# A change to a kernel

A Trainium2 kernel in raw Bass for eight cores. Each change is traced through the code before it is run; then its result is given, and at the end why.

## The inputs

From the reference program:

~~~python
kernel_name = 'mk_prb_d1_jaxref_2048_b0e0e7'
def setup_inputs(seed: int = 0):
    np.random.seed(seed)
    _w = jnp.asarray
    def _L0_attn_setup():
        import jax, jax.numpy as jnp
        import numpy as np
        key = jax.random.key(seed)
        k1, k2, k3, k4 = jax.random.split(key, 4)
        B, S, E, A = (4, 4096, 2048, 2048)
        scale = 1.0 / np.sqrt(E)
        return {'embedded': jax.random.normal(k1, (B, S, E), dtype=jnp.float32), 'Wk': jax.random.normal(k2, (A, E), dtype=jnp.float32) * scale, 'Wq': jax.random.normal(k3, (A, E), dtype=jnp.float32) * scale, 'Wv': jax.random.normal(k4, (A, E), dtype=jnp.float32) * scale}
    _L0_attn_in = _L0_attn_setup()
    def _L0_ffn_setup():
        import jax, jax.numpy as jnp
        import numpy as np
        LHS_BITS = 8
        RHS_BITS = 8
        def fake_quant(x, bits, axes):
            qmax = 2.0 ** (bits - 1) - 1.0
            amax = jnp.max(jnp.abs(x), axis=axes, keepdims=True)
            scale = jnp.where(amax > 0, amax / qmax, jnp.ones_like(amax))
            q = jnp.clip(jnp.round(x / scale), -qmax, qmax) * scale
            return x + jax.lax.stop_gradient(q - x)
        key = jax.random.key(seed)
        k1, k2, k3 = jax.random.split(key, 3)
        B, S, D, F = (4, 2048, 2048, 2048)
        x = jax.random.normal(k1, (B, S, D), dtype=jnp.float32)
        kernel = jax.random.normal(k2, (D, F), dtype=jnp.float32) * (1.0 / np.sqrt(D))
        bias = jax.random.normal(k3, (F,), dtype=jnp.float32) * 0.02
        return {'x': x, 'kernel': kernel, 'bias': bias}
    _L0_ffn_in = _L0_ffn_setup()
    _d = {
        "L0_attn_embedded": _L0_attn_in["embedded"],
        "L0_attn_Wk": _L0_attn_in["Wk"],
        "L0_attn_Wq": _L0_attn_in["Wq"],
        "L0_attn_Wv": _L0_attn_in["Wv"],
        "L0_ffn_kernel": _L0_ffn_in["kernel"],
        "L0_ffn_bias": _L0_ffn_in["bias"],
    }
    _x0 = _d["L0_attn_embedded"]
    _d["L0_attn_embedded"] = jax.random.normal(jax.random.fold_in(jax.random.key(seed), 1), (4, 4096, 2048), dtype=_x0.dtype)
    del _x0
    return _d
~~~

## The kernel

This version passes the check below. Parts that the changes do not touch are left out, as marked.

~~~python
import math
import numpy as np
from contextlib import ExitStack
import concourse.bass as bass
import concourse.mybir as mybir
from concourse.bass_utils import run_bass_kernel_spmd
F32 = mybir.dt.float32
BF16 = mybir.dt.bfloat16
AF = mybir.ActivationFunctionType
ALU = mybir.AluOpType
AX = mybir.AxisListType
S = 4096
E = 2048
NCH = E // 128
NT = S // 256
NG = NT // 4
RSQ = 1.0 / math.sqrt(E)
MAGIC = 12582912.0
NEGBIG = -1.0e30
LOWEST = -3.0e38
KB = 256
CONST_W = 1232
POOL_W = CONST_W + 203 * KB
ORDER = [("D", 0), ("D", 1), ("F", 0), ("H", 0), ("F", 1), ("D", 2), ("H", 1), ("F", 2), ("D", 3), ("H", 2),
         ("F", 3), ("H", 3)]
P_PLACES = {("D", 1): (0, range(4, 10), (8,)), ("H", 0): (1, range(1, 15), (8,)),
            ("H", 1): (2, range(4, 15), (5, 11)), ("H", 2): (3, range(5, 15), (4, 9, 14))}
PIECES = [(0, 1), (1, 1), (2, 2), (4, 2), (6, 2), (8, 2), (10, 2), (12, 2), (14, 2)]
B_BANKS = (0, 1, 2, 3, 6, 7)
class Names:
    pass
class Mem:
    def __init__(self, pool_h, ps_h):
        self.f = pool_h.ap()
        self.b = pool_h.bitcast(BF16).ap()
        self.ps = ps_h.ap()
        self.psb = ps_h.bitcast(BF16).ap()
        self.off = 0
        self.base = {"X": CONST_W, "Q": CONST_W + 64 * KB, "R": CONST_W + 128 * KB}
    def const(self, n):
        o = self.off
        self.off = o + (n + 3) // 4 * 4
        assert self.off <= CONST_W
        return self.f[:, o:o + n]
    def f32(self, region, kb, n):
        o = self.base[region] + kb * KB
        return self.f[:, o:o + n]
    def bf16(self, region, kb, n):
        o = 2 * (self.base[region] + kb * KB)
        return self.b[:, o:o + n]
    def bank(self, b, n=512):
        return self.ps[:, 512 * b:512 * b + n]
    def bankb(self, b, n=1024):
        return self.psb[:, 1024 * b:1024 * b + n]
def buffers(m):
# ... lines 56 to 59 left out
    v.identb = m.b[:, 2 * o:2 * o + 128]
    v.srow = m.const(NT)
# ... lines 62 to 71 left out
    v.scales = [m.const(4), m.const(4)]
    v.rcb = [m.const(256), m.const(256)]
# ... lines 74 to 80 left out
    v.m = [m.bf16("X", 4 * e, E) for e in range(16)]
    v.x = [m.f32("R", 32 + 8 * k, E) for k in range(3)]
    v.xnb = [m.bf16("R", 56 + 4 * k, E) for k in range(2)]
    v.nxb = [m.bf16("R", 64 + 4 * k, E) for k in range(2)]
    v.xnT = [m.bf16("R", 16 * k, 4 * E) for k in range(2)]
    v.fk = [m.f32("R", 32 + 16 * k, 2 * E) for k in range(2)]
    v.scb = m.f32("R", 64, E)
    v.stage = [m.bf16("R", 72 + k, 512) for k in range(3)]
    v.nk = m.bf16("Q", 0, 16 * E)
    v.bqb = m.f32("R", 32, E)
    v.nxl = [m.bf16("R", 8 * k, 2 * E) for k in range(2)]
    v.y = [m.f32("R", 40 + 8 * k, E) for k in range(2)]
    v.nyb = [m.bf16("R", 56 + 4 * k, E) for k in range(2)]
    v.xo = [m.f32("X", 32 + 8 * k, E) for k in range(2)]
    v.xob = [m.bf16("X", 48 + 4 * k, E) for k in range(2)]
    v.xoT = m.bf16("X", 56, 2 * E)
# ... lines 97 to 105 left out
def semaphores(sem):
    s = Names()
    s.ident = sem("ident_loaded")
    s.identb = sem("identb_loaded")
# ... lines 110 to 114 left out
    s.xnT = [sem("xnT%d_loaded" % k) for k in range(2)]
    s.fk = [sem("fk%d_loaded" % k) for k in range(2)]
    s.bias = sem("bias_loaded")
    s.rows = sem("rows_bounced")
    s.nxl = [sem("nx%d_loaded" % k) for k in range(2)]
    s.xo = [sem("xother%d_loaded" % k) for k in range(2)]
    s.xoT = sem("xnT_other_loaded")
    s.masks = sem("masks_loaded")
    s.ring = [sem("ring%d_loaded" % k) for k in range(4)]
    s.ringw = [sem("ring%d_wv_loaded" % k) for k in range(4)]
    s.qp = [sem("qp%d_loaded" % k) for k in range(2)]
    s.xf = [sem("xin%d_loaded" % k) for k in range(4)]
    s.ny = [sem("nyin%d_loaded" % k) for k in range(2)]
    s.st = [sem("stage%d_stored" % k) for k in range(3)]
    s.xns = [sem("xn%d_stored" % k) for k in range(2)]
    s.nxs = [sem("nx%d_stored" % k) for k in range(2)]
    s.xto = sem("xnT_own_stored")
    s.xtx = sem("xnT_other_stored")
    s.nys = [sem("ny%d_stored" % k) for k in range(2)]
# ... lines 134 to 136 left out
    s.pB = sem("pe_q_jobs")
    s.pC = sem("pe_ffn_jobs")
    s.pD = sem("pe_score_jobs")
    s.pE = sem("pe_p_transposed")
    s.pF = sem("pe_pv_items")
    s.pH = sem("pe_out_jobs")
    s.pmx = sem("pe_max_transposed")
    s.aM = sem("act_m_evicted")
    s.aQ = sem("act_q_evicted")
    s.asd = sem("act_root")
    s.axn = sem("act_xn_cast")
    s.anx = sem("act_nx_cast")
    s.ank = sem("act_nk_cast")
    s.aon = sem("act_other_normalised")
    s.any = sem("act_ny_cast")
    s.aexp = sem("act_exp")
# ... lines 153 to 161 left out
    s.dsc = sem("dve_scales")
# ... lines 163 to 173 left out
def score_jobs(G):
    return [(b, j) for b in range(2 * G + 2) for j in range(4) if b <= 2 * G or j >= 2]
def score_jobs_before(G):
    return sum(len(score_jobs(g)) for g in range(G))
def p_groups(G):
    return [(j, b) for j in range(4) for b in range(2 * G + 1 + j // 2)]
def p_groups_before(G):
    return sum(len(p_groups(g)) for g in range(G))
def half_block(G, j, b):
    return j % 2 == 0 and b == 2 * G + j // 2
def home(G, b):
    return b + 2 if G == 1 else b
def exps(G, j):
    last = 2 * G + j // 2
    if j % 2:
        return [(0, last + 1, False)]
    return ([(0, last, False)] if last else []) + [(last, 1, True)]
def exps_until(G, j):
    n = sum(len(exps(g, i)) for g in range(G) for i in range(4))
    return n + sum(len(exps(G, i)) for i in range(j + 1))
def pv_items(G):
    nb = 2 * G + 2
    return [(es, b, min(4, nb - b)) for es in range(4) for b in range(0, nb, 4)]
def pv_items_before(G):
    return sum(len(pv_items(g)) for g in range(G))
def ring_items(s):
    items = []
    released = [None] * 4
    uses = {}
    def add(stage, G, part, done):
        r = len(items)
        z = (0, 1, 2, 0, 1, 3)[r] if r < 6 else (2, 0, 1, 3)[(r - 6) % 4]
        loaded = (s.ringw if stage == "H" else s.ring)[z]
        uses[(stage == "H", z)] = uses.get((stage == "H", z), 0) + 1
        items.append((stage, G, part, z, loaded, 32 * uses[(stage == "H", z)], released[z]))
        released[z] = done
    for stage, G in ORDER:
        if stage == "D":
            jobs = score_jobs(G)
            for b in range(2 * G + 2):
                done = 1 + max(i for i, job in enumerate(jobs) if job[0] == b)
                add("D", G, b, (s.pD, score_jobs_before(G) + done))
        elif stage == "F":
            for i, part in enumerate(pv_items(G)):
                add("F", G, part, (s.pF, pv_items_before(G) + i + 1))
        else:
            for a in range(4):
                add("H", G, a, (s.pH, 16 * G + 4 * a + 4))
    return items
def p_places(stage, G):
    if (stage, G) not in P_PLACES:
        return {}, None
    Ge, jobs, chunks = P_PLACES[(stage, G)]
    spots = [(i, c) for i in jobs for c in chunks]
    n = len(p_groups(Ge))
    assert len(spots) >= n
    return {spot: k for k, spot in enumerate(spots[:n])}, Ge
def pv_copied(s, G, c):
    return (s.dF, c + 1) if G == 0 else (s.aF, 16 * (G - 1) + c + 1)
def job_banks():
    jobs, slabs, nxt = {}, {}, 0
    for stage, G in ORDER:
        if stage == "F":
            first = 4 if last < 4 else 0
            for es in range(4):
                slabs[(G, es)] = (first + 4 * es) % 8
            nxt = 0 if slabs[(G, 3)] == 4 else 4
        else:
            for i in range(len(score_jobs(G)) if stage == "D" else 16):
                jobs[(stage, G, i)] = last = nxt
                nxt = (nxt + 1) % 6
    return jobs, slabs
def build_nc():
    nc = bass.Bass("TRN2", target_bir_lowering=False)
    d = Names()
    d.xo = nc.dram_tensor("xo", [NT, 128, E], F32, kind="ExternalInput").ap()
    d.xx = nc.dram_tensor("xx", [NT, 128, E], F32, kind="ExternalInput").ap()
    d.wq0 = nc.dram_tensor("wq0", [128, 16, 1024], F32, kind="ExternalInput").ap()
    d.wq1 = nc.dram_tensor("wq1", [8, 128, 16, 128], F32, kind="ExternalInput").ap()
    d.wk = nc.dram_tensor("wk", [4, 128, 16, 512], F32, kind="ExternalInput").ap()
    d.wv = nc.dram_tensor("wv", [4, 128, 16, 512], F32, kind="ExternalInput").ap()
    d.fker = nc.dram_tensor("fker", [8, 128, 16, 256], F32, kind="ExternalInput").ap()
    d.fbias = nc.dram_tensor("fbias", [1, E], F32, kind="ExternalInput").ap()
    d.masks = nc.dram_tensor("masks", [128, 768], F32, kind="ExternalInput").ap()
    d.ident = nc.dram_tensor("ident", [128, 128], F32, kind="ExternalInput").ap()
    d.out = nc.dram_tensor("out", [NT, 128, E], F32, kind="ExternalOutput").ap()
    d.xnS = nc.dram_tensor("xnS", [S, E], BF16, kind="Internal").ap()
    d.xnTo = nc.dram_tensor("xnTo", [8, 128, 16, 256], BF16, kind="Internal").ap()
    d.xnTx = nc.dram_tensor("xnTx", [8, 128, 16, 256], BF16, kind="Internal").ap()
    d.qpS = nc.dram_tensor("qpS", [4, 128, 16, 512], BF16, kind="Internal").ap()
    d.nxS = nc.dram_tensor("nxS", [NT * 128, E], BF16, kind="Internal").ap()
    d.nyS = nc.dram_tensor("nyS", [NT, 128, E], BF16, kind="Internal").ap()
    d.rowS = nc.dram_tensor("rowS", [2, 8, 2, 128], F32, kind="Internal").ap()
    with ExitStack() as es:
        pool_h = es.enter_context(nc.sbuf_tensor("pool", [128, POOL_W], F32))
        ps_h = es.enter_context(nc.psum_tensor("pspool", [128, 4096], F32))
        m = Mem(pool_h, ps_h)
        u = buffers(m)
        s = semaphores(lambda name: es.enter_context(nc.semaphore(name)))
# ... lines 273 to 276 left out
            def _(e):
                sync_program(e, d, u, s)
            @block.gpsimd
            def _(e):
                gpsimd_program(e, d, u, s)
            @block.tensor
            def _(e):
                tensor_program(e, m, u, s)
            @block.scalar
            def _(e):
                scalar_program(e, d, m, u, s)
            @block.vector
            def _(e):
                vector_program(e, m, u, s)
    return nc
def chunk3(ap, k):
    return ap.rearrange("p (c k) -> p c k", k=k)
def chunk3(ap, k):
    return ap.rearrange("p (c k) -> p c k", k=k)
def ring_load(q, d, u, item):
    stage, G, part, z, loaded, _, released = item
    dst = u.ring[z]
    if released:
        q.wait_ge(released[0], released[1])
    if stage == "D":
        d3 = chunk3(dst, 512)
        q.dma_start(out=d3[:, :, 0:256], in_=d.xnTo[part]).then_inc(loaded, 16)
        q.dma_start(out=d3[:, :, 256:512], in_=d.xnTx[part]).then_inc(loaded, 16)
    elif stage == "F":
        es, b, nb = part
        for h in range(2):
            rows = d.xnS[512 * b + 256 * nb * h:512 * b + 256 * nb * (h + 1), 512 * es:512 * es + 512]
            q.dma_start(out=chunk3(dst[:, 1024 * nb * h:1024 * nb * (h + 1)], 512),
                        in_=rows.rearrange("(k p) e -> p k e", p=128)).then_inc(loaded, 16)
    else:
        for h in range(2):
            q.dma_start(out=chunk3(dst[:, 4096 * h:4096 * h + 4096], 512),
                        in_=d.wv[part, :, 8 * h:8 * h + 8, :]).then_inc(loaded, 16)
def sync_program(q, d, u, s):
    q.dma_start(out=u.identf, in_=d.ident).then_inc(s.ident, 16)
    def load_xnT(G):
        for k in range(2):
            q.wait_ge(s.xns[k], 16 * (2 * G + 2))
        for b in (2 * G, 2 * G + 1):
            for c in range(NCH):
                q.dma_start(out=u.xnT[G % 2][:, 512 * c + 256 * (b % 2):512 * c + 256 * (b % 2) + 256],
                            in_=d.xnS[512 * b:512 * b + 256, 128 * c:128 * c + 128],
                            transpose=True).then_inc(s.xnT[G % 2], 16)
    def store_xnT(G):
        q.wait_ge(s.xnT[G % 2], 512 * (G // 2 + 1))
        for b in (2 * G, 2 * G + 1):
            q.dma_start(out=d.xnTo[b], in_=chunk3(u.xnT[G % 2], 512)[:, :, 256 * (b % 2):256 * (b % 2) + 256]
                        ).then_inc(s.xto, 16)
    def load_nx(k):
        for c in range(NCH):
            q.dma_start(out=u.nxl[k % 2][:, 256 * c:256 * c + 256],
                        in_=d.nxS[256 * k:256 * k + 256, 128 * c:128 * c + 128],
                        transpose=True).then_inc(s.nxl[k % 2], 16)
    def load_other(k):
        for z in range(2):
            q.wait_ge(s.xns[z], 16 * (NT // 2 + k + 1))
        if k:
            q.wait_ge(s.xtx, 16 * k)
        for c in range(NCH):
            q.dma_start(out=u.xoT[:, 256 * c:256 * c + 256],
                        in_=d.xnS[512 * k + 256:512 * k + 512, 128 * c:128 * c + 128],
                        transpose=True).then_inc(s.xoT, 16)
    def load_qp(G):
        q.dma_start(out=u.qo[G % 2], in_=d.qpS[G].rearrange("p c k -> p (c k)")).then_inc(s.qp[G % 2], 16)
    q.wait_ge(s.pA, 48)
    load_xnT(0)
    store_xnT(0)
    q.wait_ge(s.pA, 64)
    load_xnT(1)
    store_xnT(1)
    for G in (2, 3):
        q.wait_ge(s.pB, 16 * (G - 1))
        q.wait_ge(s.xto, 32 * (G - 1))
        load_xnT(G)
        store_xnT(G)
    items = ring_items(s)
    q.wait_ge(s.pB, 48)
    q.wait_ge(s.xto, 96)
    for k in range(2):
        q.wait_ge(s.nxs[k], 128)
    load_nx(0)
    load_nx(1)
    q.wait_ge(s.pB, 64)
    for k in range(3):
        q.wait_ge(s.st[k], 16 * ((63 - k) // 3 + 1))
    q.dma_start(out=u.masks, in_=d.masks).then_inc(s.masks, 16)
    q.wait_ge(s.xto, 128)
    load_qp(0)
    for k in range(NT // 2):
        if k + 2 < NT // 2:
            q.wait_ge(s.pC, 8 * (k + 1))
            load_nx(k + 2)
        load_other(k)
        if k == 5:
            q.wait_ge(s.xtx, 32)
            ring_load(q, d, u, items[0])
            ring_load(q, d, u, items[1])
    q.wait_ge(s.aon, NT)
    ring_load(q, d, u, items[2])
    q.wait_ge(s.pC, 64)
    load_qp(1)
    q.wait_ge(s.xtx, 128)
    for r in range(3, len(items)):
        stage, G, part = items[r][0:3]
        if stage == "D" and part == 0 and G >= 2:
            q.wait_ge(s.pH, 16 * (G - 1))
            load_qp(G)
        if stage != "H":
# ... lines 390 to 394 left out
def gpsimd_program(g, d, u, s):
    def load_wq(e):
        g.dma_start(out=chunk3(u.wq[e], 128), in_=d.wq1[e]).then_inc(s.wq[e], 16)
    def load_wk(q):
        g.dma_start(out=chunk3(u.wk[q % 2], 512), in_=d.wk[q]).then_inc(s.wk[q - 1], 16)
    def load_x(n):
        if n >= 3:
            g.wait_ge(s.anx, n - 2)
        g.dma_start(out=u.x[n % 3], in_=d.xo[n]).then_inc(s.x[n % 3], 16)
    for z, (c, n) in enumerate(PIECES):
        g.dma_start(out=chunk3(u.wk[0][:, 512 * c:512 * (c + n)], 512), in_=d.wk[0, :, c:c + n, :]
                    ).then_inc(s.wk0[z], 16)
        g.dma_start(out=chunk3(u.wq0[:, 1024 * c:1024 * (c + n)], 1024), in_=d.wq0[:, c:c + n, :]
                    ).then_inc(s.wq0[z], 16)
    load_wq(0)
    load_wq(1)
    load_x(0)
    for e in range(2, 8):
        load_wq(e)
    load_wk(1)
    load_x(1)
    load_x(2)
    g.dma_start(out=u.identb, in_=d.ident).then_inc(s.identb, 16)
    g.wait_ge(s.pA, 16)
    load_wk(2)
    for n in range(3, 7):
        load_x(n)
    g.wait_ge(s.pA, 32)
    load_wk(3)
    for n in range(7, NT):
        load_x(n)
    def load_fk(z):
        g.dma_start(out=chunk3(u.fk[z % 2], 256), in_=d.fker[z]).then_inc(s.fk[z % 2], 16)
    g.wait_ge(s.anx, NT)
    load_fk(0)
    for k in range(2):
        g.wait_ge(s.xns[k], 128)
        g.wait_ge(s.nxs[k], 128)
    load_fk(1)
    for z in range(8):
        g.wait_ge(s.dsc, z + 1)
        for t in range(2):
            g.dma_start(out=d.rowS[t, z].rearrange("h p -> p h"), in_=u.scales[z % 2][:, 2 * t:2 * t + 2],
                        allow_slow_non_contiguous=True).then_inc(s.rows, 16)
        g.wait_ge(s.rows, 64 * z + 32)
        for t, dst in ((0, u.scb[:, 256 * z:256 * z + 256]), (1, u.rcb[z % 2])):
            g.dma_start(out=dst, in_=d.rowS[t, z:z + 1].rearrange("o h p -> o (h p)").partition_broadcast(128)
                        ).then_inc(s.rows, 16)
        if 1 <= z and z + 1 < 8:
            g.wait_ge(s.ank, z)
            load_fk(z + 1)
    g.wait_ge(s.ank, 7)
    g.dma_start(out=u.bqb, in_=d.fbias.partition_broadcast(128)).then_inc(s.bias, 16)
    def load_other(n):
        g.dma_start(out=u.xo[n % 2], in_=d.xx[n]).then_inc(s.xo[n % 2], 16)
    g.wait_ge(s.pB, 64)
    load_other(0)
    load_other(1)
# ... lines 453 to 460 left out
    def rows(t, z):
        return t[4 * (z // 4):4 * (z // 4) + 4, :, 512 * (z % 4):512 * (z % 4) + 512].rearrange("j p k -> p j k")
    def load_xf(t):
        g.dma_start(out=chunk3(u.xf[t % 4], 512), in_=rows(d.xo, t)).then_inc(s.xf[t % 4], 16)
    def load_ny(t):
        g.dma_start(out=chunk3(u.ny[t % 2], 512), in_=rows(d.nyS, t)).then_inc(s.ny[t % 2], 16)
# ... lines 467 to 487 left out
    for k in range(4):
        g.wait_ge(s.out[k], 64 if k < 3 else 48)
def tensor_program(t, m, u, s):
    copied = [None] * 8
    def bank_free(b):
        if copied[b]:
            t.wait_ge(copied[b][0], copied[b][1])
    for z, (c0, n) in enumerate(PIECES):
        t.wait_ge(s.wk0[z], 16)
        t.wait_ge(s.wq0[z], 16)
        for c in range(c0, c0 + n):
# ... lines 499 to 502 left out
                    p.then_inc(s.pA, 1)
                    copied[e] = (s.aM, e + 1)
    for i in range(8, 64):
        q, e, b = i // 16, i % 16, i % 8
        bank_free(b)
        if q == 0:
            t.wait_ge(s.wq[e - 8], 16)
# ... lines 510 to 514 left out
            p = t.matmul(m.bank(b), lhs, u.wk[q % 2][:, 512 * c:512 * c + 512], start=c == 0, stop=c == NCH - 1)
        p.then_inc(s.pA, 1)
        copied[b] = (s.aM, i + 1)
    for i in range(64):
        G, e, b = i // 16, i % 16, B_BANKS[i % 6]
        bank_free(b)
        if e == 0:
            t.wait_ge(s.xnT[G % 2], 512 * (G // 2 + 1))
        for c in range(NCH):
            if i == 0 and c == NCH - 1:
                t.wait_ge(s.aM, 64)
            p = t.matmul(m.bank(b), u.m[c][:, 128 * e:128 * e + 128], u.xnT[G % 2][:, 512 * c:512 * c + 512],
                         start=c == 0, stop=c == NCH - 1)
        p.then_inc(s.pB, 1)
        copied[b] = (s.aQ, i + 1)
        if i % 6 == 0 and 6 <= i <= 48:
            z = i // 6 - 1
            if z == 0:
                t.wait_ge(s.ident, 16)
# ... lines 534 to 539 left out
            copied[4 + z % 2] = (s.drd, z + 1)
    t.wait_ge(s.ank, 8)
    for i in range(64):
        n, f, b = i // 4, i % 4, i % 8
        bank_free(b)
        if f == 0 and n % 2 == 0:
            t.wait_ge(s.nxl[n // 2 % 2], 256 * (n // 4 + 1))
        for c in range(NCH):
            p = t.matmul(m.bank(b), u.nxl[n // 2 % 2][:, 256 * c + 128 * (n % 2):256 * c + 128 * (n % 2) + 128],
                         u.nk[:, E * c + 512 * f:E * c + 512 * f + 512], start=c == 0, stop=c == NCH - 1)
        p.then_inc(s.pC, 1)
        copied[b] = (s.dC, i + 1)
    items = ring_items(s)
    job_bank, slab_bank = job_banks()
    r = 0
    def ring_loaded():
        t.wait_ge(items[r][4], items[r][5])
        return u.ring[items[r][3]]
    def transpose_p(G, i):
        j, b = p_groups(G)[i]
        k = p_groups_before(G) + i
        if b == 0:
            t.wait_ge(s.aexp, exps_until(G, j))
        bank_free(6 + k % 2)
        for c in range(2 if half_block(G, j, b) else 4):
            p = t.transpose(m.bankb(6 + k % 2)[:, 128 * c:128 * c + 128],
                            u.sb[:, home(G, b), j, 128 * c:128 * c + 128], u.identb)
        p.then_inc(s.pE, 1)
        copied[6 + k % 2] = (s.aE, k + 1)
    t.wait_ge(s.identb, 16)
    for stage, G in ORDER:
        places, Ge = p_places(stage, G)
        if stage == "D":
# ... lines 573 to 635 left out
def scalar_program(a, d, m, u, s):
    def root(n):
        a.wait_ge(s.dmv, n + 1)
        a.activation(u.small[n % 2][:, 0:1], u.mv[n % 2][:, 1:2], AF.Sqrt, bias=1e-5).then_inc(s.asd, 1)
    def store_xn(src, k, kt):
        a.dma_start(out=d.xnS[128 * kt:128 * kt + 128, :], in_=src).then_inc(s.xns[k % 2], 16)
    def cast_xn(n):
        a.wait_ge(s.dxn, n + 1)
        if n >= 2:
            a.wait_ge(s.xns[n % 2], 16 * (n // 2))
        a.activation(u.xnb[n % 2], u.x[n % 3], AF.Copy).then_inc(s.axn, 1)
        a.wait_ge(s.axn, n + 1)
        store_xn(u.xnb[n % 2], n, 4 * (n // 2) + n % 2)
    def cast_nx(n):
        a.wait_ge(s.dt, n + 1)
        if n >= 2:
            a.wait_ge(s.nxs[n % 2], 16 * (n // 2))
        a.activation(u.nxb[n % 2], u.x[n % 3], AF.Copy, bias=-MAGIC).then_inc(s.anx, 1)
        a.wait_ge(s.anx, n + 1)
        a.dma_start(out=d.nxS[128 * n:128 * n + 128, :], in_=u.nxb[n % 2]).then_inc(s.nxs[n % 2], 16)
    for i in range(64):
        a.wait_ge(s.pA, i + 1)
        a.activation(u.m[i % 16][:, 512 * (i // 16):512 * (i // 16) + 512], m.bank(i % 8), AF.Copy).then_inc(s.aM, 1)
        n = (i - 10) // 3
        if 0 <= n < NT:
            if i % 3 == 1:
                root(n)
            elif i % 3 == 2:
                cast_xn(n)
            else:
                cast_nx(n)
    for i in range(64):
        a.wait_ge(s.pB, i + 1)
        if i >= 3:
            a.wait_ge(s.st[i % 3], 16 * (i // 3))
        a.activation(u.stage[i % 3], m.bank(B_BANKS[i % 6]), AF.Copy).then_inc(s.aQ, 1)
        a.wait_ge(s.aQ, i + 1)
        a.dma_start(out=d.qpS[i // 16, :, i % 16, :], in_=u.stage[i % 3]).then_inc(s.st[i % 3], 16)
        if i % 6 == 1 and 13 <= i <= 55:
            z = (i - 13) // 6
            a.wait_ge(s.dfk, z + 1)
            a.activation(chunk3(u.nk, E)[:, :, 256 * z:256 * z + 256], chunk3(u.fk[z % 2], 256), AF.Copy,
                         bias=-MAGIC).then_inc(s.ank, 1)
    def cast_ny(n):
        a.wait_ge(s.dy, n + 1)
        if n >= 2:
            a.wait_ge(s.nys[n % 2], 16 * (n // 2))
        a.activation(u.nyb[n % 2], u.y[n % 2], AF.Relu, bias=-MAGIC).then_inc(s.any, 1)
        a.wait_ge(s.any, n + 1)
        a.dma_start(out=d.nyS[n], in_=u.nyb[n % 2]).then_inc(s.nys[n % 2], 16)
    def store_other(k):
        a.wait_ge(s.xoT, 256 * (k + 1))
        a.dma_start(out=d.xnTx[k].rearrange("p c k -> p (c k)"), in_=u.xoT).then_inc(s.xtx, 16)
    for n in range(NT):
        if n:
            cast_ny(n - 1)
        root(NT + n)
        a.wait_ge(s.don, n + 1)
        if n >= 2:
            a.wait_ge(s.xns[n % 2], 16 * (NT // 2 + n // 2))
        a.activation(u.xob[n % 2], u.xo[n % 2], AF.Identity, scale=u.small[n % 2][:, 1:2],
                     bias=u.small[n % 2][:, 2:3]).then_inc(s.aon, 1)
        a.wait_ge(s.aon, n + 1)
        store_xn(u.xob[n % 2], n, 4 * (n // 2) + 2 + n % 2)
        if n % 2 and n >= 5:
            store_other((n - 5) // 2)
    cast_ny(NT - 1)
    for k in range(6, 8):
        store_other(k)
    job_bank, slab_bank = job_banks()
    for stage, G in ORDER:
        places, Ge = p_places(stage, G)
# ... lines 708 to 735 left out
def vector_program(v, m, u, s):
    k = 0
    def stats(n, x, loaded, count):
        v.wait_ge(loaded, count)
        for q in range(4):
            p = v.bn_stats(u.st6[n % 2][:, 6 * q:6 * q + 6], x[:, 512 * q:512 * q + 512])
        p.then_inc(s.dbn, 1)
        v.wait_ge(s.dbn, n + 1)
        v.bn_aggr(u.mv[n % 2], u.st6[n % 2]).then_inc(s.dmv, 1)
    def amax_scales(k, am, am2, rec, r127, scale):
        v.scalar_tensor_tensor(am2, am, 0.0, am, op0=ALU.is_equal, op1=ALU.add).then_inc(s.dch, 1)
        v.wait_ge(s.dch, k + 1)
        v.reciprocal(rec, am2).then_inc(s.dch, 1)
        v.tensor_scalar(scale, am2, 1.0 / 127.0, None, op0=ALU.mult)
        v.wait_ge(s.dch, k + 2)
        v.tensor_scalar(r127, rec, 127.0, None, op0=ALU.mult).then_inc(s.dch, 1)
        v.wait_ge(s.dch, k + 3)
        return k + 3
# ... lines 754 to 758 left out
    for n in range(NT):
# ... lines 760 to 767 left out
        v.wait_ge(s.dxn, n + 1)
        v.reduce_max(am, x, axis=AX.X, apply_absolute_value=True).then_inc(s.dch, 1)
        v.wait_ge(s.dch, k + 2)
        k = amax_scales(k + 2, am, am2, rec, r127, u.srow[:, n:n + 1])
        v.wait_ge(s.axn, n + 1)
        v.tensor_scalar(x, x, r127, MAGIC, op0=ALU.mult, op1=ALU.add).then_inc(s.dt, 1)
    def slab_max(z):
        if z == 0:
            for h in range(2):
                v.wait_ge(s.nxs[h], 128)
        v.wait_ge(s.fk[z % 2], 16 * (z // 2 + 1))
        v.tensor_reduce(u.scb[:, 256 * z:256 * z + 256], u.fk[z % 2].rearrange("p (c f) -> p f c", c=16), axis=AX.X,
                        op=ALU.max, apply_absolute_value=True).then_inc(s.dmx, 1)
    def slab_scales(z, k):
        sc = u.scales[z % 2]
        v.wait_ge(s.pmx, z + 1)
        v.tensor_reduce(u.colmax, chunk3(m.bank(4 + z % 2, 256), 128), axis=AX.X, op=ALU.max).then_inc(s.drd, 1)
        v.wait_ge(s.drd, z + 1)
        v.scalar_tensor_tensor(u.colmax, u.colmax, 0.0, u.colmax, op0=ALU.is_equal, op1=ALU.add).then_inc(s.dch, 1)
        v.wait_ge(s.dch, k + 1)
        v.reciprocal(u.colrec, u.colmax).then_inc(s.dch, 1)
        v.tensor_scalar(sc[:, 0:2], u.colmax, 1.0 / 127.0, None, op0=ALU.mult)
        v.wait_ge(s.dch, k + 2)
        v.tensor_scalar(sc[:, 2:4], u.colrec, 127.0, None, op0=ALU.mult).then_inc(s.dsc, 1)
        return k + 2
    def slab_quant(z, k):
        x = chunk3(u.fk[z % 2], 256)
        v.wait_ge(s.rows, 64 * (z + 1))
        v.tensor_tensor(x, x, u.rcb[z % 2].rearrange("p (o f) -> p o f", o=1).broadcast_to([128, 16, 256]),
                        op=ALU.mult).then_inc(s.dch, 1)
        v.wait_ge(s.dch, k + 1)
        v.tensor_scalar(x, x, MAGIC, None, op0=ALU.add).then_inc(s.dfk, 1)
        return k + 1
# ... lines 801 to 813 left out
    v.tensor_scalar(u.bqb, u.bqb, r127, MAGIC, op0=ALU.mult, op1=ALU.add).then_inc(s.dch, 1)
    v.wait_ge(s.dch, k + 1)
    v.tensor_scalar(u.bqb, u.bqb, MAGIC, scale, op0=ALU.subtract, op1=ALU.mult).then_inc(s.dch, 1)
    k += 2
    v.wait_ge(s.ank, 8)
    for n in range(NT):
        y = u.y[n % 2]
        am, am2, rec, ry = (u.ysmall[n % 2][:, i:i + 1] for i in range(4))
        for f in range(4):
            v.wait_ge(s.pC, 4 * n + f + 1)
            if f == 0 and n >= 2:
                v.wait_ge(s.any, n - 1)
            v.scalar_tensor_tensor(y[:, 512 * f:512 * f + 512], m.bank((4 * n + f) % 8), u.srow[:, n:n + 1],
                                   u.scb[:, 512 * f:512 * f + 512], op0=ALU.mult, op1=ALU.mult).then_inc(s.dC, 1)
            if f == 0:
                stats(NT + n, u.xo[n % 2], s.xo[n % 2], 16 * (n // 2 + 1))
# ... lines 830 to 840 left out
        v.tensor_scalar(y, y, ry, MAGIC, op0=ALU.mult, op1=ALU.add).then_inc(s.dy, 1)
    job_bank, slab_bank = job_banks()
    v.wait_ge(s.masks, 16)
    for stage, G in ORDER:
# ... lines 845 to 911 left out
def make_inputs(x, Wk, Wq, Wv, fk, fb):
    B = x.shape[0]
# ... lines 914 to 927 left out
    for core in range(2 * B):
# ... lines 929 to 936 left out
def assemble_out(results, B):
    out = np.empty((B, S, E), dtype=np.float32)
    for core in range(2 * B):
        b, par = core // 2, core % 2
        out[b].reshape(NT, 2, 128, E)[:, par] = np.asarray(results[core]["out"]).reshape(NT, 128, E)
    return out
_NC_CACHE = {}
def kernel(L0_attn_embedded, L0_attn_Wk, L0_attn_Wq, L0_attn_Wv,
           L0_ffn_kernel, L0_ffn_bias):
    x = np.ascontiguousarray(np.asarray(L0_attn_embedded, dtype=np.float32))
    B = x.shape[0]
# ... lines 948 to 960 left out
~~~

## The check

Each version is built for the chip and then run in the instruction-level simulator with its race detector on. The run must end, and the outputs must be finite and agree with the reference within bounds. A version can fail by a data race, a semaphore race, a deadlock, NaN or inf, wrong values, a read of memory that it has not written, or a refusal by the build. The simulator fills memory that was never written with NaN and refuses most reads of bytes that still belong to an earlier tile. The race detector takes semaphore waits and drains, with what follows from them, as order. Queue order serves between TensorE's matmuls and transposes, except in the row-tile case below; on another engine it does not order a compute instruction's write after an earlier compute instruction's read, whatever the distance. It also counts as data races, when nothing orders them, two engines on one PSUM bank and 32-partition quadrant, reads included; two matmuls from different row tiles of one tiling mode into one bank and quadrant; and two Pool instructions in which different Q7 cores both read or both write the same 16 partitions, the cores being counted from each operand's start partition. A wait on an engine's compute instruction covers its earlier compute instructions. Most reads of SBUF or PSUM bytes last written under another tensor's name are refused, padding included.

## Change 1, to the kernel above

~~~diff
--- before.py
+++ after.py
@@ -19,13 +19,14 @@
 NEGBIG = -1.0e30
 LOWEST = -3.0e38
 KB = 256
-CONST_W = 1232
-POOL_W = CONST_W + 203 * KB
+CONST_W = 976
+POOL_W = CONST_W + 204 * KB
 ORDER = [("D", 0), ("D", 1), ("F", 0), ("H", 0), ("F", 1), ("D", 2), ("H", 1), ("F", 2), ("D", 3), ("H", 2),
          ("F", 3), ("H", 3)]
 P_PLACES = {("D", 1): (0, range(4, 10), (8,)), ("H", 0): (1, range(1, 15), (8,)),
             ("H", 1): (2, range(4, 15), (5, 11)), ("H", 2): (3, range(5, 15), (4, 9, 14))}
 PIECES = [(0, 1), (1, 1), (2, 2), (4, 2), (6, 2), (8, 2), (10, 2), (12, 2), (14, 2)]
+XN_JOB = [24 + 38 * n // 15 for n in range(NT)]
 B_BANKS = (0, 1, 2, 3, 6, 7)
 class Names:
     pass
@@ -81,14 +82,16 @@
     v.m = [m.bf16("X", 4 * e, E) for e in range(16)]
     v.x = [m.f32("R", 32 + 8 * k, E) for k in range(3)]
     v.xnb = [m.bf16("R", 56 + 4 * k, E) for k in range(2)]
-    v.nxb = [m.bf16("R", 64 + 4 * k, E) for k in range(2)]
+    v.nxb = m.bf16("R", 64, E)
+    v.nxT = m.bf16("R", 68, E)
+    v.xTs = m.bf16("R", 72, E)
     v.xnT = [m.bf16("R", 16 * k, 4 * E) for k in range(2)]
     v.fk = [m.f32("R", 32 + 16 * k, 2 * E) for k in range(2)]
     v.scb = m.f32("R", 64, E)
     v.stage = [m.bf16("R", 72 + k, 512) for k in range(3)]
     v.nk = m.bf16("Q", 0, 16 * E)
     v.bqb = m.f32("R", 32, E)
-    v.nxl = [m.bf16("R", 8 * k, 2 * E) for k in range(2)]
+    v.nxl = [m.bf16("R", 4 * k, E) for k in range(4)]
     v.y = [m.f32("R", 40 + 8 * k, E) for k in range(2)]
     v.nyb = [m.bf16("R", 56 + 4 * k, E) for k in range(2)]
     v.xo = [m.f32("X", 32 + 8 * k, E) for k in range(2)]
@@ -116,9 +119,8 @@
     s.fk = [sem("fk%d_loaded" % k) for k in range(2)]
     s.bias = sem("bias_loaded")
     s.rows = sem("rows_bounced")
-    s.nxl = [sem("nx%d_loaded" % k) for k in range(2)]
+    s.nxl = [sem("nx%d_loaded" % k) for k in range(4)]
     s.xo = [sem("xother%d_loaded" % k) for k in range(2)]
-    s.xoT = sem("xnT_other_loaded")
     s.masks = sem("masks_loaded")
     s.ring = [sem("ring%d_loaded" % k) for k in range(4)]
     s.ringw = [sem("ring%d_wv_loaded" % k) for k in range(4)]
@@ -127,7 +129,7 @@
     s.ny = [sem("nyin%d_loaded" % k) for k in range(2)]
     s.st = [sem("stage%d_stored" % k) for k in range(3)]
     s.xns = [sem("xn%d_stored" % k) for k in range(2)]
-    s.nxs = [sem("nx%d_stored" % k) for k in range(2)]
+    s.nxs = sem("nxT_stored")
     s.xto = sem("xnT_own_stored")
     s.xtx = sem("xnT_other_stored")
     s.nys = [sem("ny%d_stored" % k) for k in range(2)]
@@ -140,12 +142,14 @@
     s.pE = sem("pe_p_transposed")
     s.pF = sem("pe_pv_items")
     s.pH = sem("pe_out_jobs")
+    s.ptr = sem("pe_transposed")
     s.pmx = sem("pe_max_transposed")
     s.aM = sem("act_m_evicted")
     s.aQ = sem("act_q_evicted")
     s.asd = sem("act_root")
     s.axn = sem("act_xn_cast")
     s.anx = sem("act_nx_cast")
+    s.atr = sem("act_transposes_copied")
     s.ank = sem("act_nk_cast")
     s.aon = sem("act_other_normalised")
     s.any = sem("act_ny_cast")
@@ -261,7 +265,7 @@
     d.xnTo = nc.dram_tensor("xnTo", [8, 128, 16, 256], BF16, kind="Internal").ap()
     d.xnTx = nc.dram_tensor("xnTx", [8, 128, 16, 256], BF16, kind="Internal").ap()
     d.qpS = nc.dram_tensor("qpS", [4, 128, 16, 512], BF16, kind="Internal").ap()
-    d.nxS = nc.dram_tensor("nxS", [NT * 128, E], BF16, kind="Internal").ap()
+    d.nxS = nc.dram_tensor("nxS", [NT, 128, E], BF16, kind="Internal").ap()
     d.nyS = nc.dram_tensor("nyS", [NT, 128, E], BF16, kind="Internal").ap()
     d.rowS = nc.dram_tensor("rowS", [2, 8, 2, 128], F32, kind="Internal").ap()
     with ExitStack() as es:
@@ -315,64 +319,47 @@
 def sync_program(q, d, u, s):
     q.dma_start(out=u.identf, in_=d.ident).then_inc(s.ident, 16)
     def load_xnT(G):
-        for k in range(2):
-            q.wait_ge(s.xns[k], 16 * (2 * G + 2))
+        q.wait_ge(s.xto, 64 * (G + 1))
         for b in (2 * G, 2 * G + 1):
-            for c in range(NCH):
-                q.dma_start(out=u.xnT[G % 2][:, 512 * c + 256 * (b % 2):512 * c + 256 * (b % 2) + 256],
-                            in_=d.xnS[512 * b:512 * b + 256, 128 * c:128 * c + 128],
-                            transpose=True).then_inc(s.xnT[G % 2], 16)
-    def store_xnT(G):
-        q.wait_ge(s.xnT[G % 2], 512 * (G // 2 + 1))
-        for b in (2 * G, 2 * G + 1):
-            q.dma_start(out=d.xnTo[b], in_=chunk3(u.xnT[G % 2], 512)[:, :, 256 * (b % 2):256 * (b % 2) + 256]
-                        ).then_inc(s.xto, 16)
-    def load_nx(k):
-        for c in range(NCH):
-            q.dma_start(out=u.nxl[k % 2][:, 256 * c:256 * c + 256],
-                        in_=d.nxS[256 * k:256 * k + 256, 128 * c:128 * c + 128],
-                        transpose=True).then_inc(s.nxl[k % 2], 16)
-    def load_other(k):
-        for z in range(2):
-            q.wait_ge(s.xns[z], 16 * (NT // 2 + k + 1))
-        if k:
-            q.wait_ge(s.xtx, 16 * k)
-        for c in range(NCH):
-            q.dma_start(out=u.xoT[:, 256 * c:256 * c + 256],
-                        in_=d.xnS[512 * k + 256:512 * k + 512, 128 * c:128 * c + 128],
-                        transpose=True).then_inc(s.xoT, 16)
+            q.dma_start(out=chunk3(u.xnT[G % 2], 512)[:, :, 256 * (b % 2):256 * (b % 2) + 256],
+                        in_=d.xnTo[b]).then_inc(s.xnT[G % 2], 16)
+    def bounce_scales(z):
+        q.wait_ge(s.dsc, z + 1)
+        for h in range(2):
+            q.dma_start(out=d.rowS[h, z].rearrange("h p -> p h"), in_=u.scales[z % 2][:, 2 * h:2 * h + 2],
+                        allow_slow_non_contiguous=True).then_inc(s.rows, 16)
+        q.wait_ge(s.rows, 64 * z + 32)
+        for h, dst in ((0, u.scb[:, 256 * z:256 * z + 256]), (1, u.rcb[z % 2])):
+            q.dma_start(out=dst, in_=d.rowS[h, z:z + 1].rearrange("o h p -> o (h p)").partition_broadcast(128)
+                        ).then_inc(s.rows, 16)
+    def load_nx(n):
+        q.dma_start(out=u.nxl[n % 4], in_=d.nxS[n]).then_inc(s.nxl[n % 4], 16)
     def load_qp(G):
         q.dma_start(out=u.qo[G % 2], in_=d.qpS[G].rearrange("p c k -> p (c k)")).then_inc(s.qp[G % 2], 16)
     q.wait_ge(s.pA, 48)
     load_xnT(0)
-    store_xnT(0)
     q.wait_ge(s.pA, 64)
     load_xnT(1)
-    store_xnT(1)
-    for G in (2, 3):
-        q.wait_ge(s.pB, 16 * (G - 1))
-        q.wait_ge(s.xto, 32 * (G - 1))
-        load_xnT(G)
-        store_xnT(G)
+    for z in range(8):
+        bounce_scales(z)
+        if z in (1, 4):
+            G = 2 if z == 1 else 3
+            q.wait_ge(s.pB, 16 * (G - 1))
+            load_xnT(G)
     items = ring_items(s)
     q.wait_ge(s.pB, 48)
-    q.wait_ge(s.xto, 96)
-    for k in range(2):
-        q.wait_ge(s.nxs[k], 128)
-    load_nx(0)
-    load_nx(1)
+    q.wait_ge(s.nxs, 16 * NT)
+    for n in range(4):
+        load_nx(n)
     q.wait_ge(s.pB, 64)
     for k in range(3):
         q.wait_ge(s.st[k], 16 * ((63 - k) // 3 + 1))
     q.dma_start(out=u.masks, in_=d.masks).then_inc(s.masks, 16)
-    q.wait_ge(s.xto, 128)
     load_qp(0)
-    for k in range(NT // 2):
-        if k + 2 < NT // 2:
-            q.wait_ge(s.pC, 8 * (k + 1))
-            load_nx(k + 2)
-        load_other(k)
-        if k == 5:
+    for n in range(4, NT):
+        q.wait_ge(s.pC, 4 * (n - 3))
+        load_nx(n)
+        if n == 10:
             q.wait_ge(s.xtx, 32)
             ring_load(q, d, u, items[0])
             ring_load(q, d, u, items[1])
@@ -380,9 +367,12 @@
     ring_load(q, d, u, items[2])
     q.wait_ge(s.pC, 64)
     load_qp(1)
-    q.wait_ge(s.xtx, 128)
     for r in range(3, len(items)):
         stage, G, part = items[r][0:3]
+        if r == 5:
+            q.wait_ge(s.xtx, 128)
+            for k in range(2):
+                q.wait_ge(s.xns[k], 256)
         if stage == "D" and part == 0 and G >= 2:
             q.wait_ge(s.pH, 16 * (G - 1))
             load_qp(G)
@@ -406,43 +396,31 @@
                     ).then_inc(s.wk0[z], 16)
         g.dma_start(out=chunk3(u.wq0[:, 1024 * c:1024 * (c + n)], 1024), in_=d.wq0[:, c:c + n, :]
                     ).then_inc(s.wq0[z], 16)
-    load_wq(0)
-    load_wq(1)
-    load_x(0)
-    for e in range(2, 8):
+    for e in range(8):
         load_wq(e)
     load_wk(1)
-    load_x(1)
-    load_x(2)
+    for n in range(3):
+        load_x(n)
     g.dma_start(out=u.identb, in_=d.ident).then_inc(s.identb, 16)
     g.wait_ge(s.pA, 16)
     load_wk(2)
-    for n in range(3, 7):
+    for n in range(3, 6):
         load_x(n)
     g.wait_ge(s.pA, 32)
     load_wk(3)
-    for n in range(7, NT):
+    for n in range(6, NT):
         load_x(n)
     def load_fk(z):
         g.dma_start(out=chunk3(u.fk[z % 2], 256), in_=d.fker[z]).then_inc(s.fk[z % 2], 16)
     g.wait_ge(s.anx, NT)
     load_fk(0)
+    g.wait_ge(s.ptr, 4 * NT)
     for k in range(2):
         g.wait_ge(s.xns[k], 128)
-        g.wait_ge(s.nxs[k], 128)
     load_fk(1)
-    for z in range(8):
-        g.wait_ge(s.dsc, z + 1)
-        for t in range(2):
-            g.dma_start(out=d.rowS[t, z].rearrange("h p -> p h"), in_=u.scales[z % 2][:, 2 * t:2 * t + 2],
-                        allow_slow_non_contiguous=True).then_inc(s.rows, 16)
-        g.wait_ge(s.rows, 64 * z + 32)
-        for t, dst in ((0, u.scb[:, 256 * z:256 * z + 256]), (1, u.rcb[z % 2])):
-            g.dma_start(out=dst, in_=d.rowS[t, z:z + 1].rearrange("o h p -> o (h p)").partition_broadcast(128)
-                        ).then_inc(s.rows, 16)
-        if 1 <= z and z + 1 < 8:
-            g.wait_ge(s.ank, z)
-            load_fk(z + 1)
+    for z in range(2, 8):
+        g.wait_ge(s.ank, z - 1)
+        load_fk(z)
     g.wait_ge(s.ank, 7)
     g.dma_start(out=u.bqb, in_=d.fbias.partition_broadcast(128)).then_inc(s.bias, 16)
     def load_other(n):
@@ -492,6 +470,14 @@
     def bank_free(b):
         if copied[b]:
             t.wait_ge(copied[b][0], copied[b][1])
+    def transpose_tile(src, k):
+        for h in range(2):
+            bank_free(6 + h)
+            for c in range(8):
+                p = t.transpose(m.bankb(6 + h)[:, 128 * c:128 * c + 128],
+                                src[:, 1024 * h + 128 * c:1024 * h + 128 * c + 128], u.identb)
+            p.then_inc(s.ptr, 1)
+            copied[6 + h] = (s.atr, k + h + 1)
     for z, (c0, n) in enumerate(PIECES):
         t.wait_ge(s.wk0[z], 16)
         t.wait_ge(s.wq0[z], 16)
@@ -503,7 +489,7 @@
                     p.then_inc(s.pA, 1)
                     copied[e] = (s.aM, e + 1)
     for i in range(8, 64):
-        q, e, b = i // 16, i % 16, i % 8
+        q, e, b = i // 16, i % 16, i % 6
         bank_free(b)
         if q == 0:
             t.wait_ge(s.wq[e - 8], 16)
@@ -515,11 +501,21 @@
             p = t.matmul(m.bank(b), lhs, u.wk[q % 2][:, 512 * c:512 * c + 512], start=c == 0, stop=c == NCH - 1)
         p.then_inc(s.pA, 1)
         copied[b] = (s.aM, i + 1)
+        if i in XN_JOB:
+            n = XN_JOB.index(i)
+            if n == 0:
+                t.wait_ge(s.identb, 16)
+            t.wait_ge(s.axn, n + 1)
+            transpose_tile(u.xnb[n % 2], 4 * n)
+        if i - 1 in XN_JOB:
+            n = XN_JOB.index(i - 1)
+            t.wait_ge(s.anx, n + 1)
+            transpose_tile(u.nxb, 4 * n + 2)
     for i in range(64):
         G, e, b = i // 16, i % 16, B_BANKS[i % 6]
         bank_free(b)
         if e == 0:
-            t.wait_ge(s.xnT[G % 2], 512 * (G // 2 + 1))
+            t.wait_ge(s.xnT[G % 2], 32 * (G // 2 + 1))
         for c in range(NCH):
             if i == 0 and c == NCH - 1:
                 t.wait_ge(s.aM, 64)
@@ -527,7 +523,7 @@
                          start=c == 0, stop=c == NCH - 1)
         p.then_inc(s.pB, 1)
         copied[b] = (s.aQ, i + 1)
-        if i % 6 == 0 and 6 <= i <= 48:
+        if i % 6 == 1 and 7 <= i <= 49:
             z = i // 6 - 1
             if z == 0:
                 t.wait_ge(s.ident, 16)
@@ -540,15 +536,20 @@
             copied[4 + z % 2] = (s.drd, z + 1)
     t.wait_ge(s.ank, 8)
     for i in range(64):
-        n, f, b = i // 4, i % 4, i % 8
+        n, f, b = i // 4, i % 4, i % 6
         bank_free(b)
-        if f == 0 and n % 2 == 0:
-            t.wait_ge(s.nxl[n // 2 % 2], 256 * (n // 4 + 1))
+        if f == 0:
+            t.wait_ge(s.nxl[n % 4], 16 * (n // 4 + 1))
         for c in range(NCH):
-            p = t.matmul(m.bank(b), u.nxl[n // 2 % 2][:, 256 * c + 128 * (n % 2):256 * c + 128 * (n % 2) + 128],
+            p = t.matmul(m.bank(b), u.nxl[n % 4][:, 128 * c:128 * c + 128],
                          u.nk[:, E * c + 512 * f:E * c + 512 * f + 512], start=c == 0, stop=c == NCH - 1)
         p.then_inc(s.pC, 1)
         copied[b] = (s.dC, i + 1)
+        if f == 1 and n >= 1:
+            t.wait_ge(s.aon, n)
+            transpose_tile(u.xob[(n - 1) % 2], 64 + 2 * (n - 1))
+    t.wait_ge(s.aon, NT)
+    transpose_tile(u.xob[(NT - 1) % 2], 64 + 2 * (NT - 1))
     items = ring_items(s)
     job_bank, slab_bank = job_banks()
     r = 0
@@ -566,7 +567,6 @@
                             u.sb[:, home(G, b), j, 128 * c:128 * c + 128], u.identb)
         p.then_inc(s.pE, 1)
         copied[6 + k % 2] = (s.aE, k + 1)
-    t.wait_ge(s.identb, 16)
     for stage, G in ORDER:
         places, Ge = p_places(stage, G)
         if stage == "D":
@@ -639,31 +639,47 @@
         a.activation(u.small[n % 2][:, 0:1], u.mv[n % 2][:, 1:2], AF.Sqrt, bias=1e-5).then_inc(s.asd, 1)
     def store_xn(src, k, kt):
         a.dma_start(out=d.xnS[128 * kt:128 * kt + 128, :], in_=src).then_inc(s.xns[k % 2], 16)
+    def copy_transposed(dst, k):
+        for h in range(2):
+            a.wait_ge(s.ptr, k + h + 1)
+            a.activation(dst[:, 8 * h:8 * h + 8, :], chunk3(m.bankb(6 + h), 128), AF.Copy).then_inc(s.atr, 1)
+        a.wait_ge(s.atr, k + 2)
     def cast_xn(n):
         a.wait_ge(s.dxn, n + 1)
         if n >= 2:
+            a.wait_ge(s.ptr, 4 * (n - 2) + 2)
             a.wait_ge(s.xns[n % 2], 16 * (n // 2))
         a.activation(u.xnb[n % 2], u.x[n % 3], AF.Copy).then_inc(s.axn, 1)
         a.wait_ge(s.axn, n + 1)
         store_xn(u.xnb[n % 2], n, 4 * (n // 2) + n % 2)
     def cast_nx(n):
         a.wait_ge(s.dt, n + 1)
-        if n >= 2:
-            a.wait_ge(s.nxs[n % 2], 16 * (n // 2))
-        a.activation(u.nxb[n % 2], u.x[n % 3], AF.Copy, bias=-MAGIC).then_inc(s.anx, 1)
-        a.wait_ge(s.anx, n + 1)
-        a.dma_start(out=d.nxS[128 * n:128 * n + 128, :], in_=u.nxb[n % 2]).then_inc(s.nxs[n % 2], 16)
+        if n:
+            a.wait_ge(s.ptr, 4 * n)
+        a.activation(u.nxb, u.x[n % 3], AF.Copy, bias=-MAGIC).then_inc(s.anx, 1)
     for i in range(64):
         a.wait_ge(s.pA, i + 1)
-        a.activation(u.m[i % 16][:, 512 * (i // 16):512 * (i // 16) + 512], m.bank(i % 8), AF.Copy).then_inc(s.aM, 1)
-        n = (i - 10) // 3
-        if 0 <= n < NT:
-            if i % 3 == 1:
-                root(n)
-            elif i % 3 == 2:
-                cast_xn(n)
-            else:
-                cast_nx(n)
+        a.activation(u.m[i % 16][:, 512 * (i // 16):512 * (i // 16) + 512], m.bank(i if i < 8 else i % 6),
+                     AF.Copy).then_inc(s.aM, 1)
+        if i in XN_JOB:
+            n = XN_JOB.index(i)
+            if n:
+                a.wait_ge(s.xto, 16 * n)
+            copy_transposed(chunk3(u.xTs, 128), 4 * n)
+            a.dma_start(out=d.xnTo[n // 2, :, :, 128 * (n % 2):128 * (n % 2) + 128],
+                        in_=chunk3(u.xTs, 128)).then_inc(s.xto, 16)
+        if i - 1 in XN_JOB:
+            n = XN_JOB.index(i - 1)
+            if n:
+                a.wait_ge(s.nxs, 16 * n)
+            copy_transposed(chunk3(u.nxT, 128), 4 * n + 2)
+            a.dma_start(out=d.nxS[n], in_=u.nxT).then_inc(s.nxs, 16)
+        if i + 3 in XN_JOB:
+            root(XN_JOB.index(i + 3))
+        if i + 2 in XN_JOB:
+            cast_xn(XN_JOB.index(i + 2))
+        if i + 1 in XN_JOB:
+            cast_nx(XN_JOB.index(i + 1))
     for i in range(64):
         a.wait_ge(s.pB, i + 1)
         if i >= 3:
@@ -671,8 +687,8 @@
         a.activation(u.stage[i % 3], m.bank(B_BANKS[i % 6]), AF.Copy).then_inc(s.aQ, 1)
         a.wait_ge(s.aQ, i + 1)
         a.dma_start(out=d.qpS[i // 16, :, i % 16, :], in_=u.stage[i % 3]).then_inc(s.st[i % 3], 16)
-        if i % 6 == 1 and 13 <= i <= 55:
-            z = (i - 13) // 6
+        if i % 6 == 2 and 14 <= i <= 56:
+            z = (i - 14) // 6
             a.wait_ge(s.dfk, z + 1)
             a.activation(chunk3(u.nk, E)[:, :, 256 * z:256 * z + 256], chunk3(u.fk[z % 2], 256), AF.Copy,
                          bias=-MAGIC).then_inc(s.ank, 1)
@@ -683,25 +699,28 @@
         a.activation(u.nyb[n % 2], u.y[n % 2], AF.Relu, bias=-MAGIC).then_inc(s.any, 1)
         a.wait_ge(s.any, n + 1)
         a.dma_start(out=d.nyS[n], in_=u.nyb[n % 2]).then_inc(s.nys[n % 2], 16)
-    def store_other(k):
-        a.wait_ge(s.xoT, 256 * (k + 1))
-        a.dma_start(out=d.xnTx[k].rearrange("p c k -> p (c k)"), in_=u.xoT).then_inc(s.xtx, 16)
+    def other_transposed(n):
+        if n % 2 == 0 and n:
+            a.wait_ge(s.xtx, 16 * (n // 2))
+        copy_transposed(chunk3(u.xoT, 256)[:, :, 128 * (n % 2):128 * (n % 2) + 128], 64 + 2 * n)
+        if n % 2:
+            a.dma_start(out=d.xnTx[n // 2].rearrange("p c k -> p (c k)"), in_=u.xoT).then_inc(s.xtx, 16)
     for n in range(NT):
         if n:
             cast_ny(n - 1)
         root(NT + n)
         a.wait_ge(s.don, n + 1)
         if n >= 2:
+            a.wait_ge(s.ptr, 64 + 2 * (n - 1))
             a.wait_ge(s.xns[n % 2], 16 * (NT // 2 + n // 2))
         a.activation(u.xob[n % 2], u.xo[n % 2], AF.Identity, scale=u.small[n % 2][:, 1:2],
                      bias=u.small[n % 2][:, 2:3]).then_inc(s.aon, 1)
         a.wait_ge(s.aon, n + 1)
         store_xn(u.xob[n % 2], n, 4 * (n // 2) + 2 + n % 2)
-        if n % 2 and n >= 5:
-            store_other((n - 5) // 2)
+        if n:
+            other_transposed(n - 1)
     cast_ny(NT - 1)
-    for k in range(6, 8):
-        store_other(k)
+    other_transposed(NT - 1)
     job_bank, slab_bank = job_banks()
     for stage, G in ORDER:
         places, Ge = p_places(stage, G)
@@ -773,8 +792,8 @@
         v.tensor_scalar(x, x, r127, MAGIC, op0=ALU.mult, op1=ALU.add).then_inc(s.dt, 1)
     def slab_max(z):
         if z == 0:
-            for h in range(2):
-                v.wait_ge(s.nxs[h], 128)
+            v.wait_ge(s.ptr, 4 * NT)
+            v.wait_ge(s.nxs, 16 * NT)
         v.wait_ge(s.fk[z % 2], 16 * (z // 2 + 1))
         v.tensor_reduce(u.scb[:, 256 * z:256 * z + 256], u.fk[z % 2].rearrange("p (c f) -> p f c", c=16), axis=AX.X,
                         op=ALU.max, apply_absolute_value=True).then_inc(s.dmx, 1)
@@ -823,7 +842,7 @@
             v.wait_ge(s.pC, 4 * n + f + 1)
             if f == 0 and n >= 2:
                 v.wait_ge(s.any, n - 1)
-            v.scalar_tensor_tensor(y[:, 512 * f:512 * f + 512], m.bank((4 * n + f) % 8), u.srow[:, n:n + 1],
+            v.scalar_tensor_tensor(y[:, 512 * f:512 * f + 512], m.bank((4 * n + f) % 6), u.srow[:, n:n + 1],
                                    u.scb[:, 512 * f:512 * f + 512], op0=ALU.mult, op1=ALU.mult).then_inc(s.dC, 1)
             if f == 0:
                 stats(NT + n, u.xo[n % 2], s.xo[n % 2], 16 * (n // 2 + 1))
~~~

### Trace

1. The diff hunk by hunk.
 - Constants: `CONST_W` goes 1232→976, the tail 203→204 KB units; `XN_JOB` is new.
 - Buffers: `nxb` becomes one tile at R 64; `nxT` R 68 and `xTs` R 72 are new; `nxl` becomes four 4 KiB tiles.
 - Semaphores: `nxl` four, `nxs` one, `xoT` gone, `ptr` and `atr` new.
 - DRAM: `nxS` becomes [NT,128,E].
 - Sync: DMA transposes become plain loads gated by `xto`; it takes over the scale bounce; the `xtx` 128 wait moves to r == 5.
 - Pool: load order changes, the bounce goes, `load_fk` is gated by `ank` alone.
 - PE: `transpose_tile` on banks 6 and 7; jobs A and C use `i % 6`; slab transposes move to `i % 6 == 1`.
 - ACT: `copy_transposed`, new schedule, `other_transposed`.
 - DVE: `slab_max(0)` waits `ptr` and `nxs`; the C bank is `% 6`.

2. Space. 976 + 204·256 = 53200 words, and 1232 + 203·256 = 53200: the same pool. R now has 76 KB units, so `xTs` (E bf16 = 4 KiB, R 72–76) ends at the pool's end. Part of the `const` calls is left out, so the assert against 976 cannot be summed.

3. `XN_JOB` by hand: 24, 26, 29, 31, 34, 36, …, 56, 59, 62. All are distinct, with gaps of 2 or 3, so nx(15) falls at job 63, the last.

4. Do banks 6 and 7 pass cleanly between PE and ACT? At i = 24, `bank_free(6)` waits `aM` 7 from job 6. xn(0) gives `ptr` 1, 2 and sets `copied` to `atr` 1, 2; nx(0) gives 3, 4. ACT copies in the same order. Jobs i ≥ 8 stay on banks 0–5, and ACT reads `m.bank(i if i < 8 else i % 6)`. Each bank holds 8 × 128 bf16 = 2 KiB. The outputs are bf16 for bf16 input, as the Trainium skill's PSUM page requires of a transpose. The banks hold.

5. Does the A phase deadlock? PE after job 24 needs `axn` 1, made by ACT at i = 22; after job 25 it needs `anx` 1, ACT at i = 23. At i = 23 ACT runs `root(1)` before `cast_nx(0)`; `root(1)` needs `dmv` 2. DVE's tile 0 waits for `axn` 1, already issued at 22, and not for `anx`. At i = 25 ACT copies nx(0) before `cast_nx(1)`, which waits `ptr` 4. Pool's `load_x(5)` needs `anx` 3 (ACT i = 28), before pA 32, so `load_wk(3)` follows in time for job 48. No cycle appears in the printed lines.

6. Reuse of `xnb` and `nxb`: `a.wait_ge(s.ptr, 4 * (n - 2) + 2)` covers the transposes of xn(n−2), and `xns` its store. `a.wait_ge(s.ptr, 4 * n)` covers nx(n−1). Both are closed by those waits.

7. `xTs` inside phase A: tile n waits `a.wait_ge(s.xto, 16 * n)` before its copy, so each store is finished before the next write. Tile 15, at i = 62, waits 240, copies, and issues the last store, which will carry `xto` to 256.

8. Who writes R 72–76 next? `v.stage = [m.bf16("R", 72 + k, 512) ...]` stays in place: 1 KiB each at R 72, 73, 74. So `stage[0]` is the first kilobyte of `xTs`. ACT's phase B at i = 0 does `a.wait_ge(s.pB, i + 1)` and then writes `u.stage[0]`; the `st` wait begins only at i = 3. Is the store of tile 15 finished by then?

9. What pB 1 implies. PE's job 0 waits `bank_free(0)` (an `aM` count), `xnT[0]` ≥ 32 and `aM` 64. The load behind `xnT[0]` 32 follows `q.wait_ge(s.xto, 64 * (G + 1))` with G = 0, that is 64: four stores out of sixteen. `aM` 64 says ACT evicted job 63, which follows the issue of the store in ACT's queue and not its completion. At i = 63 ACT itself waits `nxs` 240, which is the store of nx(14), issued before the tile-15 `xTs` store. The Trainium skill's DMA page says that only the full count means that all of a DMA's data has landed, and that completion is not FIFO per issuing engine. So neither shared queue nor issue order helps.

10. Where is `xto` 256 awaited at all? Only in sync's `load_xnT(3)`, after `bounce_scales(4)` and pB 32. That is long after the `stage[0]` write at i = 0, as well as those of `stage[1]` and `stage[2]` at i = 1 and 2. No line is left out between the two ACT loops. The store's read of R 72–75 and three ACT writes are therefore unordered. In time a whole job of 16 matmuls separates them, so the values may well come out right, but the detector goes by waits.

11. The neighbour regions for contrast: `scb` (R 64–72) covers `nxb` and `nxT`, and `slab_max(0)` waits `ptr` 64 and `nxs` 256. That pair is closed; the same wait for `xTs` against `stage` is missing.

12. Scale bounce on sync: slab z's `dsc` follows `fk(z)`, which follows `ank` z−1, hence quant(z−2) and its `rows` count. `rcb` and `scales` reuse is ordered. Bounce 1 needs PE job 13 and bounce 4 needs job 31, while `xnT(2)` and `xnT(3)` are needed at jobs 32 and 48: no cycle. `load_fk(1)` overwrites R 48–64 after `ptr` 64 and `xns` 128, and `anx` 16 covers `x`.

13. Phase C: `xob(n)` waits `ptr` 64 + 2(n−1), the end of xob(n−2)'s transposes. Ring item 4 (D1, b = 2) reads `xnTx[2]` before the r == 5 wait; `aon` 16 follows ACT's `xtx` ≥ 96 wait in `other_transposed(12)`, so it is ordered. `nxl` at R 0–16 follows pB 48, when `xnT[0]` has been read for the last time, and later tiles wait pC 4(n−3).

14. Weighing: the one fault found is step 10, and it holds on every schedule, since no wait joins `xto` 256 to ACT's first `stage` writes. It comes early, at the start of phase B. The unseen `const` total is the only competing doubt. The forecast is a data race in SBUF, between the last `xTs` store and ACT's write of `stage[0]`.

Verdict before the run: it fails with a data race (chance of passing: 4 in 100).

### Result

The version failed with a data race.

~~~text
RaceCondition: Single-core race (core 0)
WRITE(pool) without proper synchronization with prior op READ(pool) that updates xnT_own_stored to 256, but this WRITE only waited on xnT_own_stored >= 240. The prior op is SDMA packets on HWDGE queue of Activation (qActDynamicHW) engines 0,1,2,3,4,5,6,7,8,9,10,11,12,13,14,15 (#46 on engine 0).
Prior Instruction I-9527 : ACT DMACopy out=[dt.bfloat16@xnTo_set+3670144:[[256, 2048], [1, 1], [1, 128]]] in=[dt.bfloat16@pool_set+104352:[[106400, 128], [128, 16], [1, 128]]] queue=qActDynamicHW mode=Copy oob_is_err=True cce_op=AluOpType.bypass single_packet=False ant_dge_precooked=False  update:S[xnT_own_stored]+=16
Current Instruction I-9538 : ACT Activation out=[dt.bfloat16@pool_set+104352:[[106400, 128], [1, 512]]] in=[dt.float32@pspool_set:[[4096, 128], [1, 512]], 0, 1, 0] func=ActivationFunctionType.Copy  update:S[act_q_evicted]++1
~~~

## Trying a fix

Step 10 found this race: I-9527 is tile 15's `xTs` store, raising `xnT_own_stored` to 256, and I-9538 is ACT's first `stage[0]` write. The 240 is ACT's wait before tile 15's copy. ACT needs the full 256 before phase B.

~~~diff
--- before.py
+++ after.py
@@ -681,4 +681,5 @@
         if i + 1 in XN_JOB:
             cast_nx(XN_JOB.index(i + 1))
+    a.wait_ge(s.xto, 16 * NT)
     for i in range(64):
         a.wait_ge(s.pB, i + 1)
~~~

Sixteen stores add 16 each, so 256 is reachable. All are issued by ACT before the wait, so it closes no cycle, and ACT's order then covers all three `stage` tiles. The pairs of `nxT` and `nxb` with `scb`, and of `xoT` with the ring, have printed waits. A second fault in phase C or at the ring's unseen addresses remains the main risk, though the printed counts agree. Chance of passing: 85 in 100.

The patched version passed the check.

The run confirms that the added wait ends the race and closes no cycle; the patched version was not run on a chip. It cures the fault: ACT writes no `stage` tile until all sixteen `xTs` stores are complete. No part of the change is given up, and PE's first phase B job can still run beside the last store. A PE wait for `xto` 256 before that job's `pB` increment would also do.

## Why change 1 failed

The deciding rule is from the Trainium skill's DMA page: only the full count means that all of a DMA's data has landed, and completion is not FIFO per issuing engine. Before the change there was no `xTs`: `nxb` ended at R 72, so `stage` shared no bytes with a buffer of phase A in the printed lines.

On a chip the store could pick up `stage` bytes and corrupt `xnTo`. The hazard is real, though sixteen matmuls likely hide it; not run.

The trace in hindsight. Steps 7 to 10 decided it. Too broad in step 1: "`load_fk` is gated by `ank` alone" holds only from slab 2 on, since `load_fk(0)` waits `anx` and `load_fk(1)` waits `ptr` and `xns`; and "plain loads gated by `xto`" holds for `xnT` only, since the `nxl` loads wait `nxs` or `pC`. Step 10's "Only in sync's `load_xnT(3)`" holds among the printed lines. Step 2 left the `const` total open; the version built and ran, which settles it. The patched version, which differs only in the added wait, passed, which supports steps 12 and 13 in the simulator.

To carry over. When a change puts a new DMA-stored staging buffer over bytes that a later phase writes, check that the later phase's first write is ordered after the last store's completion, for example by a wait, on its own engine or on one it depends on, for that store's full count, not just the count that guarded the buffer's own reuse.
